# A change to a kernel

A Trainium2 kernel in Tile for eight cores. Each change is traced through the code before it is run; then its result is given, and at the end why.

## The inputs

From the reference program:

~~~python
kernel_name = 'mk_flamingo_gated_d2_seqx_r4_ef8174'
~~~

The reference program's inputs, by name, type and shape, before any split over the cores:

~~~text
x: bfloat16 [16, 112, 256]
ctx_1024: bfloat16 [16, 375, 256]
g_xattn: bfloat16 [2]
g_ffn: bfloat16 [2]
L0_xattn_ln_gamma: bfloat16 [256]
L0_xattn_ln_beta: bfloat16 [256]
L0_xattn_w_q: bfloat16 [256, 1024]
L0_xattn_w_kv: bfloat16 [256, 2048]
L0_xattn_w_out: bfloat16 [1024, 256]
L0_xattn_b_out: bfloat16 [256]
L0_xattn_gate: bfloat16 [1]
L0_ffn_w_freq_real: bfloat16 [256, 256]
L0_ffn_w_freq_imag: bfloat16 [256, 256]
L0_ffn_bias: bfloat16 [256]
L1_xattn_Wq: bfloat16 [256, 256]
L1_xattn_bq: bfloat16 [256]
L1_xattn_Wk: bfloat16 [256, 256]
L1_xattn_bk: bfloat16 [256]
L1_xattn_Wv: bfloat16 [256, 256]
L1_xattn_bv: bfloat16 [256]
L1_ffn_scale: bfloat16 [256]
L1_ffn_gate_w: bfloat16 [16, 256]
L1_ffn_gate_b: bfloat16 [16]
L1_ffn_mlp1_w: bfloat16 [16, 512, 256]
L1_ffn_mlp1_b: bfloat16 [16, 512]
L1_ffn_mlp2_w: bfloat16 [16, 256, 256]
L1_ffn_mlp2_b: bfloat16 [16, 256]
~~~

## The kernel

This version passes the check below.

~~~python
import ml_dtypes
import numpy as np
import concourse.bass as bass
from concourse import mybir
CORES = ("core_a", "core_b", "hbm")
BF = mybir.dt.bfloat16
F32 = mybir.dt.float32
FH = mybir.dt.float16
ALU = mybir.AluOpType
ACT = mybir.ActivationFunctionType
NB = 2
S = 112
D = 256
SK = 375
KC = 125
NC3 = 3
NH = 16
E = 16
EPS = 1e-5
def input_shard_spec():
    return {"x": (CORES, None, None), "ctx_1024": (CORES, None, None)}
def _dft_constants():
    n = np.arange(D)
    ang = 2 * np.pi * ((n[:, None] * n[None, :]) % D) / D
    c, s = np.cos(ang), np.sin(ang)
    return np.stack([c, s, -s], axis=1).astype(np.float16)
def kernel(tc, ins, outs):
    nc = tc.nc
    out = outs[0]
    V, SC, PL, PE, SP = nc.vector, nc.scalar, nc.gpsimd, nc.tensor, nc.sync
    dft_d = nc.inline_tensor(_dft_constants(), name="dft_consts")
    ident_d = nc.inline_tensor(np.eye(128).astype(ml_dtypes.bfloat16), name="ident_const")
    with (
        tc.sbuf_pool(name="cst", bufs=1) as cst,
        tc.sbuf_pool(name="wk", bufs=2) as wk,
        tc.psum_pool(name="psum", bufs=5) as psp,
        tc.psum_pool(name="psc", bufs=2) as psc,
        tc.psum_pool(name="psy", bufs=1) as psy,
    ):
        def ps(shape, dt=F32):
            return psp.tile(shape, dt, name="ps", tag="ps")
        def pc(shape, dt=F32):
            return psc.tile(shape, dt, name="pc", tag="pc")
        def ct(shape, dt, name):
            return cst.tile(shape, dt, name=name)
        def colvec(eng, name, dram):
            t = ct([128, 2], BF, name)
            with nc.allow_non_contiguous_dma(reason="small per-partition vector"):
                eng.dma_start(out=t[:], in_=dram[:].rearrange("(k p) -> p k", p=128))
            return t
        def bcast(eng, name, dram, n, parts):
            t = ct([parts, n], BF, name)
            eng.dma_start(out=t[:], in_=dram[:].unsqueeze(0).to_broadcast([parts, n]))
            return t
        ident = ct([128, 128], BF, "ident")
        ctx = ct([KC, NB * NC3, D], BF, "ctx")
        x = ct([S, NB, D], BF, "x")
        wq = ct([128, 2, 1024], BF, "wq")
        wkv = ct([128, 2, 2048], BF, "wkv")
        wout = ct([128, 8, D], BF, "wout")
        SC.dma_start(out=x[:], in_=ins["x"][:, :, :].rearrange("b p d -> p b d"))
        SP.dma_start(out=ident[:], in_=ident_d[:, :])
        SP.dma_start(out=ctx[:], in_=ins["ctx_1024"][:, :, :].rearrange("b (c p) d -> p (b c) d", p=KC))
        gamma = colvec(PL, "gamma", ins["L0_xattn_ln_gamma"])
        beta = colvec(PL, "beta", ins["L0_xattn_ln_beta"])
        SC.dma_start(out=wq[:], in_=ins["L0_xattn_w_q"][:, :].rearrange("(k p) n -> p k n", p=128))
        wkv_d = ins["L0_xattn_w_kv"][:, :].rearrange("(k p) n -> p k n", p=128)
        SP.dma_start(out=wkv[:, :, 0:512], in_=wkv_d[:, :, 0:512])
        SP.dma_start(out=wkv[:, :, 1024:1536], in_=wkv_d[:, :, 1024:1536])
        SP.dma_start(out=wkv[:, :, 512:1024], in_=wkv_d[:, :, 512:1024])
        SP.dma_start(out=wkv[:, :, 1536:2048], in_=wkv_d[:, :, 1536:2048])
        gx = bcast(SC, "gx", ins["g_xattn"], 2, 128)
        gf = bcast(SC, "gf", ins["g_ffn"], 2, 128)
        gt = bcast(SC, "gt", ins["L0_xattn_gate"], 1, 128)
        identh = ct([128, 128], FH, "identh")
        V.tensor_copy(out=identh[:], in_=ident[:])
        nhalf = ct([128, 2], F32, "nhalf")
        V.memset(nhalf[:], -0.5)
        qbd = ct([128, NB, 8, 2, S], FH, "qbd")
        V.memset(qbd[:], 0.0)
        v = ct([KC, NB, NC3, NH, 65], BF, "v")
        V.memset(v[:, :, :, :, 64:65], 1.0)
        v1 = ct([KC, NB, NC3, 257], BF, "v1")
        V.memset(v1[:, :, :, 256:257], 1.0)
        th = ct([128, 5], F32, "th")
        SC.activation(out=th[:, 0:2], in_=gx[:], func=ACT.Tanh)
        SC.activation(out=th[:, 2:4], in_=gf[:], func=ACT.Tanh)
        SC.activation(out=th[:, 4:5], in_=gt[:], func=ACT.Tanh)
        def stats(src):
            st = wk.tile([S, 6], F32, name="bnst")
            V.bn_stats(out=st[:], in_=src)
            mv = wk.tile([S, 2], F32, name="bnmv", bufs=4)
            V.bn_aggr(out=mv[:], in_=st[:])
            return mv
        def rsqrt(src):
            n = src.shape[-1]
            r = wk.tile([S, 2], F32, name="rstd", bufs=4)
            PL.tensor_tensor(out=r[:, 0:n], in0=src, in1=nhalf[0:S, 0:n], op=ALU.pow)
            return r
        def affine(src, a, b):
            t = wk.tile([S, 1], F32, name="veps", bufs=4)
            V.tensor_scalar(out=t[:], in0=src, scalar1=a, scalar2=b, op0=ALU.mult, op1=ALU.add)
            return t
        def normalize(dst, src, mv, r):
            V.tensor_scalar(out=dst, in0=src, scalar1=mv[:, 0:1], scalar2=r, op0=ALU.subtract, op1=ALU.mult)
        def transpose2(src, evac):
            p = pc([128, 2, S], FH)
            for kk in range(2):
                PE.transpose(out=p[:, kk, :], in_=src[:, kk * 128:(kk + 1) * 128], identity=identh[0:S, 0:S])
            evac(p)
        xnT = ct([128, 2, NB, S], FH, "xnT")
        for b in range(NB):
            mv = stats(x[:, b, :])
            ve = affine(mv[:, 1:2], 1.0 + EPS, EPS * EPS)
            r = rsqrt(ve[:])
            xn = wk.tile([S, D], FH, name="xn")
            normalize(xn[:], x[:, b, :], mv, r[:, 0:1])
            def ev(p, b=b):
                for kk in range(2):
                    V.tensor_scalar(out=xnT[:, kk, b, :], in0=p[:, kk, :], scalar1=gamma[:, kk:kk + 1],
                                    scalar2=beta[:, kk:kk + 1], op0=ALU.mult, op1=ALU.add)
            transpose2(xn, ev)
        ctxT = ct([128, 2, NB, SK], BF, "ctxT")
        for b in range(NB):
            for kk in range(2):
                p = ps([128, NC3, 128], BF)
                for c in range(NC3):
                    PE.transpose(out=p[:, c, 0:KC], in_=ctx[:, b * NC3 + c, kk * 128:(kk + 1) * 128],
                                 identity=ident[0:KC, 0:KC])
                cp = V.tensor_copy if kk else SC.copy
                cp(out=ctxT[:, kk, b, :].rearrange("p (c n) -> p c n", c=NC3), in_=p[:, :, 0:KC])
        for o2 in range(4):
            p = ps([128, 2, NB, S])
            for oo in range(2):
                oc = o2 * 2 + oo
                for kk in range(2):
                    PE.matmul(out=p[:, oo, :, :], lhsT=wq[:, kk, oc * 128:(oc + 1) * 128], rhs=xnT[:, kk, :, :],
                              start=kk == 0, stop=kk == 1)
            for hf in range(2):
                rows = slice(hf * 64, hf * 64 + 64)
                cp = V.tensor_copy if hf else SC.copy
                cp(out=qbd[rows, :, o2 * 2:o2 * 2 + 2, hf, :].rearrange("p b o s -> p o b s"), in_=p[rows, :, :, :])
        SP.dma_start(out=wout[:], in_=ins["L0_xattn_w_out"][:, :].rearrange("(k p) n -> p k n", p=128))
        bout = bcast(SP, "bout", ins["L0_xattn_b_out"], D, S)
        dft = ct([128, 2, 3, D], FH, "dft")
        wre = ct([128, 2, D], BF, "wre")
        wim = ct([128, 2, D], BF, "wim")
        SP.dma_start(out=dft[:], in_=dft_d[:, :, :].rearrange("(k p) t n -> p k t n", p=128))
        SP.dma_start(out=wre[:], in_=ins["L0_ffn_w_freq_real"][:, :].rearrange("(k p) n -> p k n", p=128))
        SP.dma_start(out=wim[:], in_=ins["L0_ffn_w_freq_imag"][:, :].rearrange("(k p) n -> p k n", p=128))
        l1wv = ct([128, 2, D], BF, "l1wv")
        SP.dma_start(out=l1wv[:], in_=ins["L1_xattn_Wv"][:, :].rearrange("(k p) n -> p k n", p=128))
        fbias = bcast(PL, "fbias", ins["L0_ffn_bias"], D, S)
        bq = colvec(PL, "bq", ins["L1_xattn_bq"])
        bv = bcast(PL, "bv", ins["L1_xattn_bv"], D, S)
        rsc = colvec(SP, "rsc", ins["L1_ffn_scale"])
        gw = ct([E, D], BF, "gw")
        SP.dma_start(out=gw[:], in_=ins["L1_ffn_gate_w"][:, :])
        b1 = ct([E, 512], BF, "b1")
        SP.dma_start(out=b1[:], in_=ins["L1_ffn_mlp1_b"][:, :])
        gbias = bcast(SP, "gbias", ins["L1_ffn_gate_b"], E, S)
        b2 = ct([128, D], BF, "b2")
        V.memset(b2[:], 0.0)
        SP.dma_start(out=b2[0:E, :], in_=ins["L1_ffn_mlp2_b"][:, :])
        l1wqT = ct([128, 2, D], BF, "l1wqT")
        SP.dma_start_transpose(out=l1wqT[:], in_=ins["L1_xattn_Wq"][:, :])
        l1wkT = ct([128, 2, D], BF, "l1wkT")
        SP.dma_start_transpose(out=l1wkT[:], in_=ins["L1_xattn_Wk"][:, :])
        EG = 4
        w1T, w2T = [], []
        w1d = ins["L1_ffn_mlp1_w"][:, :, :].rearrange("e i h -> (e i) h")
        w2d = ins["L1_ffn_mlp2_w"][:, :, :].rearrange("e h i -> (e h) i")
        for g in range(E // EG):
            t1 = ct([128, 2, EG * 512], BF, f"w1T{g}")
            SP.dma_start_transpose(out=t1[:], in_=w1d[g * EG * 512:(g + 1) * EG * 512, :])
            t2 = ct([128, 2, EG * 256], BF, f"w2T{g}")
            SP.dma_start_transpose(out=t2[:], in_=w2d[g * EG * 256:(g + 1) * EG * 256, :])
            w1T.append(t1)
            w2T.append(t2)
        c0 = ct([128, 1], F32, "c0")
        PL.tensor_tensor(out=c0[:], in0=th[:, 0:1], in1=th[:, 4:5], op=ALU.mult)
        c1, c2, c3 = th[:, 2:3], th[:, 1:2], th[:, 3:4]
        def scaled(name, src, c):
            t = ct([S, D], F32, name)
            PL.tensor_scalar(out=t[:], in0=src[:], scalar1=c[0:S, :], scalar2=None, op0=ALU.mult)
            return t
        bout_s = scaled("bout_s", bout, c0)
        xb0 = []
        for b in range(NB):
            t = ct([S, D], F32, f"xb0_{b}")
            PL.tensor_tensor(out=t[:], in0=x[:, b, :], in1=bout_s[:], op=ALU.add)
            xb0.append(t)
        fb_s = scaled("fb_s", fbias, c1)
        bv_s = scaled("bv_s", bv, c2)
        kT = ct([128, NB, 8, SK], FH, "kT")
        x1s, x1fs = [None] * NB, [None] * NB
        def attention(b):
            pT = wk.tile([KC, 8 * NC3 * 2 * S + 16], BF, name="pT", tag=f"pT{b}", bufs=1)
            V.memset(pT[:, 8 * NC3 * 2 * S:], 0.0)
            att = wk.tile([S, NH, 64], FH, name="att")
            def kproj(oc):
                p = ps([128, SK])
                for kk in range(2):
                    PE.matmul(out=p[:], lhsT=wkv[:, kk, oc * 128:(oc + 1) * 128], rhs=ctxT[:, kk, b, :],
                              start=kk == 0, stop=kk == 1)
                V.tensor_copy(out=kT[:, b, oc, :], in_=p[:])
            def vproj(i):
                hf, c = divmod(i, NC3)
                p = ps([KC, 8, 64])
                for kk in range(2):
                    PE.matmul(out=p[:], lhsT=ctxT[:, kk, b, c * KC:(c + 1) * KC],
                              rhs=wkv[:, kk, 1024 + hf * 512:1024 + (hf + 1) * 512], start=kk == 0, stop=kk == 1)
                cp = V.tensor_copy if i % 2 else SC.copy
                cp(out=v[:, b, c, hf * 8:hf * 8 + 8, 0:64], in_=p[:])
            def scores(u):
                p = ps([KC, 2, 2 * S])
                for t in range(2):
                    pr, c = divmod(u * 2 + t, NC3)
                    PE.matmul(out=p[:, t, :], lhsT=kT[:, b, pr, c * KC:(c + 1) * KC], rhs=qbd[:, b, pr, :, :],
                              start=True, stop=True)
                SC.activation(out=pT[:, u * 4 * S:(u + 1) * 4 * S], in_=p[:].rearrange("p a s -> p (a s)"),
                              func=ACT.Exp, scale=0.125)
            def values(g):
                p = ps([128, 4, 65])
                for hh in range(4):
                    h = g * 4 + hh
                    for c in range(NC3):
                        off = ((h // 2) * NC3 + c) * 2 * S + (h % 2) * S
                        PE.matmul(out=p[:, hh, :], lhsT=pT[:, off:off + 128], rhs=v[:, b, c, h, :],
                                  start=c == 0, stop=c == 2)
                rc = wk.tile([S, 4], F32, name="rc")
                V.reciprocal(out=rc[:], in_=p[0:S, :, 64])
                V.tensor_tensor(out=att[:, g * 4:g * 4 + 4, :], in0=p[0:S, :, 0:64],
                                in1=rc[:].unsqueeze(2).to_broadcast([S, 4, 64]), op=ALU.mult)
            kproj(0)
            kproj(1)
            for pr2 in range(4):
                for u in range(pr2 * 3, pr2 * 3 + 3):
                    scores(u)
                if pr2 < 3:
                    kproj(2 * pr2 + 2)
                    kproj(2 * pr2 + 3)
                if pr2 < 2:
                    for i in range(NC3):
                        vproj(pr2 * NC3 + i)
                if pr2:
                    values(pr2 - 1)
            values(3)
            attT = wk.tile([128, 8, S], FH, name="attT")
            af = att[:].rearrange("p h d -> p (h d)")
            for q in range(2):
                p = ps([128, 4, S], FH)
                for j in range(4):
                    jj = q * 4 + j
                    PE.transpose(out=p[:, j, :], in_=af[:, jj * 128:(jj + 1) * 128], identity=identh[0:S, 0:S])
                V.tensor_copy(out=attT[:, q * 4:q * 4 + 4, :], in_=p[:])
            p = ps([S, D])
            for j in range(8):
                PE.matmul(out=p[:], lhsT=attT[:, j, :], rhs=wout[:, j, :], start=j == 0, stop=j == 7)
            x1 = ct([S, D], F32, f"x1_{b}")
            V.scalar_tensor_tensor(out=x1[:], in0=p[:], scalar=c0[0:S, :], in1=xb0[b][:], op0=ALU.mult, op1=ALU.add)
            x1f = ct([S, D], F32, f"x1f_{b}")
            PL.tensor_tensor(out=x1f[:], in0=x1[:], in1=fb_s[:], op=ALU.add)
            x1s[b], x1fs[b] = x1, x1f
        arT = ct([128, 2, D], FH, "arT")
        aiT = ct([128, 2, D], FH, "aiT")
        mm = ct([128, 2, D], FH, "mm")
        wqk = ct([128, 2, D], FH, "wqk")
        bqk = ct([128, 2], F32, "bqk")
        gwT = ct([128, 2, E], BF, "gwT")
        b1T = ct([128, 4, E], F32, "b1T")
        b1m = ct([128, 4, E], F32, "b1m")
        def spectral_matrix():
            for oc in range(2):
                for dst, t0, t1 in ((arT, (wre, 0), (wim, 1)), (aiT, (wim, 0), (wre, 2))):
                    p = ps([128, D])
                    n = 0
                    for w, t in (t0, t1):
                        for kk in range(2):
                            PE.matmul(out=p[:], lhsT=w[:, kk, oc * 128:(oc + 1) * 128], rhs=dft[:, kk, t, :],
                                      start=n == 0, stop=n == 3)
                            n += 1
                    SC.copy(out=dst[:, oc, :], in_=p[:])
            for nk in range(2):
                p = ps([128, D])
                n = 0
                for a, t in ((arT, 0), (aiT, 2)):
                    for kk in range(2):
                        PE.matmul(out=p[:], lhsT=a[:, kk, nk * 128:(nk + 1) * 128], rhs=dft[:, kk, t, :],
                                  start=n == 0, stop=n == 3)
                        n += 1
                SC.mul(out=mm[:, nk, :], in_=p[:], mul=1.0 / D)
        def score_matrix():
            p = ps([128, 2, D])
            for oc in range(2):
                for kk in range(2):
                    PE.matmul(out=p[:, oc, :], lhsT=l1wqT[:, kk, oc * 128:(oc + 1) * 128], rhs=l1wkT[:, kk, :],
                              start=kk == 0, stop=kk == 1)
            SC.copy(out=wqk[:], in_=p[:])
            p = ps([128, 2])
            for oc in range(2):
                for kk in range(2):
                    PE.matmul(out=p[:, oc:oc + 1], lhsT=l1wkT[:, kk, oc * 128:(oc + 1) * 128], rhs=bq[:, kk:kk + 1],
                              start=kk == 0, stop=kk == 1)
            V.tensor_copy(out=bqk[:], in_=p[:])
        def keys_values(b):
            for c in range(NC3):
                p = ps([KC, D])
                for kk in range(2):
                    PE.matmul(out=p[:], lhsT=ctxT[:, kk, b, c * KC:(c + 1) * KC], rhs=l1wv[:, kk, :],
                              start=kk == 0, stop=kk == 1)
                SC.copy(out=v1[:, b, c, 0:256], in_=p[:])
        def small_transposes():
            p = ps([128, 6, E], BF)
            for kk in range(2):
                PE.transpose(out=p[:, kk, :], in_=gw[:, kk * 128:(kk + 1) * 128], identity=ident[0:E, 0:E])
            b1v = b1[:].rearrange("e (j i t) -> e j t i", j=2, t=2)
            for j in range(2):
                for t in range(2):
                    PE.transpose(out=p[:, 2 + j * 2 + t, :], in_=b1v[:, j, t, :], identity=ident[0:E, 0:E])
            V.tensor_copy(out=gwT[:], in_=p[:, 0:2, :])
            V.tensor_copy(out=b1T[:], in_=p[:, 2:6, :])
            V.tensor_scalar(out=b1m[:], in0=p[:, 2:6, :], scalar1=-7.0, scalar2=None, op0=ALU.add)
        tT = ct([128, 2, NB, S], FH, "tT")
        rT = ct([128, NB, S], BF, "rT")
        gbc = ct([128, NB, E, S], BF, "gbc")
        xrs = [None] * NB
        last_exp = [None] * NB
        last_pool = [None]
        def chain(b):
            mv = stats(x1s[b][:])
            ve = affine(mv[:, 1:2], 1.0, EPS)
            r = rsqrt(ve[:])
            xn = wk.tile([S, D], FH, name="xn")
            normalize(xn[:], x1s[b][:], mv, r[:, 0:1])
            nT = wk.tile([128, 2, S], FH, name="nT")
            transpose2(xn, lambda p: V.tensor_copy(out=nT[:], in_=p[:]))
            p = pc([S, D])
            for kk in range(2):
                PE.matmul(out=p[:], lhsT=nT[:, kk, :], rhs=mm[:, kk, :], start=kk == 0, stop=kk == 1)
            x2 = ct([S, D], F32, f"x2_{b}")
            V.scalar_tensor_tensor(out=x2[:], in0=p[:], scalar=c1[0:S, :], in1=x1fs[b][:], op0=ALU.mult, op1=ALU.add)
            x2v = ct([S, D], F32, f"x2v_{b}")
            PL.tensor_tensor(out=x2v[:], in0=x2[:], in1=bv_s[:], op=ALU.add)
            mv = stats(x2[:])
            ve = affine(mv[:, 1:2], 1.0, EPS)
            r = rsqrt(ve[:])
            xn = wk.tile([S, D], FH, name="xn")
            normalize(xn[:], x2[:], mv, r[:, 0:1])
            nT = wk.tile([128, 2, S], FH, name="nT")
            transpose2(xn, lambda p: V.tensor_copy(out=nT[:], in_=p[:]))
            q1T = wk.tile([128, 2, S], FH, name="q1T")
            p = pc([128, 2, S])
            for oc in range(2):
                for kk in range(2):
                    PE.matmul(out=p[:, oc, :], lhsT=wqk[:, kk, oc * 128:(oc + 1) * 128], rhs=nT[:, kk, :],
                              start=kk == 0, stop=kk == 1)
            for oc in range(2):
                V.tensor_scalar(out=q1T[:, oc, :], in0=p[:, oc, :], scalar1=bqk[:, oc:oc + 1], scalar2=None, op0=ALU.add)
            p = pc([KC, NC3, S])
            for c in range(NC3):
                for kk in range(2):
                    PE.matmul(out=p[:, c, :], lhsT=ctxT[:, kk, b, c * KC:(c + 1) * KC], rhs=q1T[:, kk, :],
                              start=kk == 0, stop=kk == 1)
            p1 = wk.tile([KC, NC3, S], BF, name="p1")
            last_exp[b] = SC.activation(out=p1[:], in_=p[:], func=ACT.Exp, scale=1.0 / 16.0)
            p = pc([S, 257])
            for c in range(NC3):
                PE.matmul(out=p[:], lhsT=p1[:, c, :], rhs=v1[:, b, c, :], start=c == 0, stop=c == 2)
            rc = wk.tile([S, 1], F32, name="rc1")
            V.reciprocal(out=rc[:], in_=p[:, 256:257])
            rc2 = wk.tile([S, 1], F32, name="rc2")
            V.tensor_tensor(out=rc2[:], in0=rc[:], in1=c2[0:S, :], op=ALU.mult)
            x3 = ct([S, D], F32, f"x3_{b}")
            V.scalar_tensor_tensor(out=x3[:], in0=p[:, 0:256], scalar=rc2[:], in1=x2v[:], op0=ALU.mult, op1=ALU.add)
            mv = stats(x3[:])
            ve2 = wk.tile([S, 2], F32, name="ve2")
            V.tensor_scalar(out=ve2[:, 0:1], in0=mv[:, 1:2], scalar1=1.0 + EPS, scalar2=EPS * EPS, op0=ALU.mult, op1=ALU.add)
            V.tensor_scalar(out=ve2[:, 1:2], in0=mv[:, 1:2], scalar1=1.0, scalar2=EPS, op0=ALU.mult, op1=ALU.add)
            r = rsqrt(ve2[:])
            xn = wk.tile([S, D], FH, name="xn")
            normalize(xn[:], x3[:], mv, r[:, 0:1])
            def ev(p):
                for kk in range(2):
                    V.tensor_scalar(out=tT[:, kk, b, :], in0=p[:, kk, :], scalar1=rsc[:, kk:kk + 1], scalar2=None, op0=ALU.mult)
            transpose2(xn, ev)
            p = pc([S, E])
            for kk in range(2):
                PE.matmul(out=p[:], lhsT=tT[:, kk, b, :], rhs=gwT[:, kk, :], start=kk == 0, stop=kk == 1)
            g = wk.tile([S, E], F32, name="glog")
            V.tensor_tensor(out=g[:], in0=p[:], in1=gbias[:], op=ALU.add)
            m8 = wk.tile([S, 8], F32, name="m8")
            V.max(out=m8[:], in_=g[:])
            gm = wk.tile([S, E], F32, name="gm")
            V.tensor_scalar(out=gm[:], in0=g[:], scalar1=m8[:, 0:1], scalar2=None, op0=ALU.subtract)
            ge = wk.tile([S, E], F32, name="ge")
            V.tensor_scalar(out=ge[:], in0=g[:], scalar1=m8[:, 3:4], scalar2=None, op0=ALU.is_ge)
            ex = wk.tile([S, E], F32, name="ex")
            last_exp[b] = SC.activation(out=ex[:], in_=gm[:], func=ACT.Exp)
            exm = wk.tile([S, E], F32, name="exm")
            sm = wk.tile([S, 1], F32, name="sm")
            V.scalar_tensor_tensor(out=exm[:], in0=ex[:], scalar=1.0, in1=ge[:], op0=ALU.mult, op1=ALU.mult, accum_out=sm[:])
            rs = wk.tile([S, 1], F32, name="rs")
            V.reciprocal(out=rs[:], in_=sm[:])
            rt = wk.tile([S, 128], BF, name="rt")
            V.memset(rt[:, E:], 0.0)
            V.tensor_scalar(out=rt[:, 0:E], in0=exm[:], scalar1=rs[:], scalar2=None, op0=ALU.mult)
            p = pc([128, S], BF)
            PE.transpose(out=p[:], in_=rt[:], identity=ident[0:S, 0:S])
            V.tensor_copy(out=rT[:, b, :], in_=p[:])
            for e4 in range(E // 4):
                p = pc([128, 4, S])
                for t in range(4):
                    e = e4 * 4 + t
                    PE.matmul(out=p[:, t, :], lhsT=ident[:, e:e + 1].to_broadcast([128, 128]), rhs=rT[:, b, :], start=True, stop=True)
                SC.mul(out=gbc[:, b, e4 * 4:e4 * 4 + 4, :], in_=p[:], mul=1.0 / 1.702)
            n3 = wk.tile([S, D], F32, name="n3")
            PL.tensor_scalar(out=n3[:], in0=x3[:], scalar1=mv[:, 0:1], scalar2=r[:, 1:2], op0=ALU.subtract, op1=ALU.mult)
            n3c = wk.tile([S, D], F32, name="n3c")
            PL.tensor_scalar(out=n3c[:], in0=n3[:], scalar1=c3[0:S, :], scalar2=None, op0=ALU.mult)
            xr = ct([S, D], F32, f"xr_{b}")
            PL.tensor_tensor(out=xr[:], in0=n3c[:], in1=x3[:], op=ALU.add)
            xrs[b] = xr
        yb = psy.tile([S, NB, D], F32, name="yb")
        ys = [yb[:, b, :] for b in range(NB)]
        left = [E] * NB
        def order_after(inst, first):
            tc.add_manual_dep(inst.ins, first.ins.name,
                              mybir.DependencyInfo(mybir.DependencyClass.NoSync, mybir.DependencyReason.DATA),
                              reason="one activation table set at a time")
        def expert(e, bs, silu):
            nb = len(bs)
            b0 = bs[0]
            n = nb * S
            w1 = w1T[e // EG][:].rearrange("p k (e i t) -> p k e t i", e=EG, t=2)
            w2 = w2T[e // EG][:].rearrange("p k (e h) -> p k e h", e=EG)
            el = e % EG
            if nb == 1:
                p = ps([128, 2, 2, n])
                hp = [p[:, 0, :, :], p[:, 1, :, :]]
            else:
                hp = [ps([128, 2, n])[:], ps([128, 2, n])[:]]
            for t in (1, 0):
                for j in range(2):
                    for kk in range(2):
                        PE.matmul(out=hp[t][:, j, :], lhsT=w1[:, kk, el, t, j * 128:(j + 1) * 128],
                                  rhs=tT[:, kk, b0:b0 + nb, :], start=kk == 0, stop=kk == 1)
            def wt(nm):
                return wk.tile([128, 2, n], BF, name=nm, bufs=3)[:]
            gl, li, sg, l1, s1, s2 = wt("gl"), wt("li"), wt("sg"), wt("l1"), wt("s1"), wt("s2")
            for j in range(2):
                SC.activation(out=li[:, j, :], in_=hp[1][:, j, :], func=ACT.Relu, bias=b1m[:, j * 2 + 1, e:e + 1])
            V.tensor_scalar(out=l1, in0=li, scalar1=0.0, scalar2=8.0, op0=ALU.min, op1=ALU.add)
            gb = gbc[:, b0:b0 + nb, e, :].unsqueeze(1).to_broadcast([128, 2, nb, S])
            last_pool[0] = PL.tensor_tensor(out=s1.rearrange("p j (b s) -> p j b s", b=nb), in0=l1.rearrange("p j (b s) -> p j b s", b=nb),
                             in1=gb, op=ALU.mult)
            for j in range(2):
                V.tensor_scalar(out=gl[:, j, :], in0=hp[0][:, j, :], scalar1=b1T[:, j * 2, e:e + 1], scalar2=7.0,
                                op0=ALU.add, op1=ALU.min)
            if silu:
                a = SC.activation(out=sg, in_=gl, func=ACT.Silu, scale=1.702)
                order_after(a, last_exp[NB - 1])
            else:
                th1, u = wt("th1"), wt("u")
                SC.activation(out=th1, in_=gl, func=ACT.Tanh, scale=0.851)
                V.tensor_scalar(out=u, in0=th1, scalar1=0.851, scalar2=0.851, op0=ALU.mult, op1=ALU.add)
                V.tensor_tensor(out=sg, in0=u, in1=gl, op=ALU.mult)
            V.tensor_tensor(out=s2, in0=sg, in1=s1, op=ALU.mult)
            for i, b in enumerate(bs):
                left[b] -= 1
                for j in range(2):
                    PE.matmul(out=ys[b], lhsT=s2[:, j, i * S:(i + 1) * S], rhs=w2[:, j, el, :],
                              start=False, stop=(left[b] == 0 and j == 1), skip_group_check=True)
        GROUPS = [list(range(8))]
        res = [ct([S, D], BF, f"res{b}") for b in range(NB)]
        every = [wk.tile([S, 8, D], BF, name=f"every{b}", tag=f"pT{b}", bufs=1) for b in range(NB)]
        def start_y(b):
            PE.matmul(out=ys[b], lhsT=rT[:, b, :], rhs=b2[:], start=False, stop=False, skip_group_check=True)
        def finish(b):
            V.scalar_tensor_tensor(out=res[b][:], in0=ys[b], scalar=c3[0:S, :], in1=xrs[b][:], op0=ALU.mult, op1=ALU.add)
        zz = ct([1, 640], BF, "zz")
        V.memset(zz[:], 0.0)
        PE.matmul(out=yb[:], lhsT=zz[:, 0:S], rhs=zz[:, 128:640], start=True, stop=False, skip_group_check=True)
        attention(0)
        spectral_matrix()
        score_matrix()
        keys_values(0)
        small_transposes()
        chain(0)
        attention(1)
        keys_values(1)
        chain(1)
        K = 8
        start_y(0)
        start_y(1)
        for e in range(K):
            expert(e, [0], False)
        tc.hold_ready_signals(GROUPS, last_pool[0].ins)
        with tc.collective(replica_groups=GROUPS, shared_outs=[t[:] for t in every], sems=NB) as cc:
            incs = []
            for e in range(K, E):
                expert(e, [0, 1], True)
            finish(0)
            incs.append(cc.remote_dma_broadcast_einops(every[0][:], res[0][:], remote_sem=cc.sems[0], repeat="R p f -> S p R f"))
            for e in range(K):
                expert(e, [1], True)
            finish(1)
            incs.append(cc.remote_dma_broadcast_einops(every[1][:], res[1][:], remote_sem=cc.sems[1], repeat="R p f -> S p R f"))
            for b in range(NB):
                cc.wait_inc(cc.sems[b], incs[b], acquire=[every[b][:]])
        for b in range(NB):
            SP.dma_start(out=out[:, :, :].rearrange("(r b) p d -> b p r d", b=NB)[b], in_=every[b][:])
~~~

## The check

Each version is built for the chip and then run in the instruction-level simulator with its race detector on. The run must end, and the outputs must be finite and agree with the reference within bounds. A version can fail by a data race, a semaphore race, a deadlock, NaN or inf, wrong values, a read of memory that it has not written, or a refusal by the build. The simulator fills memory that was never written with NaN and refuses most reads of bytes that still belong to an earlier tile. Tile gives a tile its slot at its first write; tiles of one tag take their slots in the order in which the code first writes them, while other ready work may be reordered; a deadlock over slots is found when the kernel is built. The race detector takes semaphore waits and drains, with what follows from them, as order. Queue order serves between TensorE's matmuls and transposes, except in the row-tile case below; on another engine it does not order a compute instruction's write after an earlier compute instruction's read, whatever the distance. It also counts as data races, when nothing orders them, two engines on one PSUM bank and 32-partition quadrant, reads included; two matmuls from different row tiles of one tiling mode into one bank and quadrant; and two Pool instructions in which different Q7 cores both read or both write the same 16 partitions, the cores being counted from each operand's start partition. A wait on an engine's compute instruction covers its earlier compute instructions. Most reads of SBUF or PSUM bytes last written under another tensor's name are refused, padding included.

## Change 1, to the kernel above

~~~diff
--- before.py
+++ after.py
@@ -41,8 +41,11 @@
             return psp.tile(shape, dt, name="ps", tag="ps")
         def pc(shape, dt=F32):
             return psc.tile(shape, dt, name="pc", tag="pc")
+        made = {}
         def ct(shape, dt, name):
-            return cst.tile(shape, dt, name=name)
+            if name not in made:
+                made[name] = cst.tile(shape, dt, name=name)
+            return made[name]
         def colvec(eng, name, dram):
             t = ct([128, 2], BF, name)
             with nc.allow_non_contiguous_dma(reason="small per-partition vector"):
@@ -495,6 +498,13 @@
         start_y(1)
         for e in range(K):
             expert(e, [0], False)
+        flg = ct([1, 1], mybir.dt.int32, "flg")
+        V.tensor_scalar(out=flg[:], in0=xrs[1][0:1, 0:1], scalar1=1e30, scalar2=None, op0=ALU.is_ge)
+        bad = nc.values_load(flg[:], min_val=0, max_val=1)
+        with tc.If(bad > 0):
+            sv = list(xrs), list(last_exp)
+            chain(1)
+            xrs[:], last_exp[:] = sv
         tc.hold_ready_signals(GROUPS, last_pool[0].ins)
         with tc.collective(replica_groups=GROUPS, shared_outs=[t[:] for t in every], sems=NB) as cc:
             incs = []
~~~

### Trace

1. Hunk 1 adds `made = {}` and makes `ct` return the earlier tile for a repeated name; it touches every tile of `cst`. Hunk 2, after the first eight experts, adds `flg` ([1,1] int32), a VectorE compare of `xrs[1][0:1, 0:1]` against 1e30, `nc.values_load`, and `tc.If(bad > 0)` around a second `chain(1)`, with `xrs` and `last_exp` saved and restored. It touches tags of `wk`, tag `pc`, and `x2_1`, `x2v_1`, `x3_1`, `xr_1`, `tT`, `rT`, `gbc`.

2. Does the cache merge two tiles that were separate? Names built in loops are `w1T{g}`, `w2T{g}`, `xb0_{b}`, `x1_{b}`, `x1f_{b}`, `x2_{b}`, `x2v_{b}`, `x3_{b}`, `xr_{b}`, `res{b}`, each with its own index. Fixed names such as `b1`, `b1T`, `b1m`, `bv`, `bv_s`, `v`, `v1` differ. `x1_0` and `xb0_0` differ too. Before hunk 2 no name repeats, so the cache changes nothing there.

3. In the second `chain(1)` the repeats are `x2_1`, `x2v_1`, `x3_1`, `xr_1`. Without the cache, a second tile of a one-slot tag would have displaced the first, and `finish(1)` would read the earlier `xr_1`. With it, the same objects return, so the bytes keep one name whichever branch runs.

4. Space. `cst`, padded to 32 B: through `ctxT` 47872; through `l1wkT` 59744; with `w1T` 32768 and `w2T` 16384, 108896; through `kT` 126048; through `gbc` 139264; twelve S by D fp32 tiles bring 151552; `res` and `zz` bring 153856. `wk`: both `pT` 21568, `att` 4096, `attT` 3584, six expert tags 16128, `th1` and `u` 2688, `n3` and `n3c` 4096, the rest 6208, so 58368. The sum is 212224. The Trainium skill's SBUF page gives about 208 KiB usable. `flg` pads to 32 B: 212256, with about 600 B left. The other repeated tiles use existing tags.

5. Operands. `V.tensor_scalar(out=flg[:], in0=xrs[1][0:1, 0:1], scalar1=1e30, ...)` has one SBUF fp32 input and an SBUF int32 output at partition 0; `is_ge` gives 0.0 or 1.0, which converts exactly. `xr_1` was written by `PL.tensor_tensor(out=xr[:], in0=n3c[:], in1=x3[:], ...)` in full, under that name. The Pool to VectorE edge is a traced tile dependency. `flg` is written before `values_load` reads it, and that value lies in [0, 1].

6. Which branch runs? `xr_1` is `x3` plus a gated normalized term, finite and far below 1e30, so `flg` is 0 and the body is skipped. Could something later read bytes that only the body writes? The body's `wk` and `pc` tiles are local to `chain`. The tiles read afterwards, `tT`, `rT`, `gbc`, `xr_1`, were filled by the first `chain(1)` under the same names.

7. Python state: the body rebinds `xrs[1]` and `last_exp[1]`. `sv = list(xrs), list(last_exp)` copies both, and `xrs[:], last_exp[:] = sv` restores. Thus `order_after(a, last_exp[NB - 1])` names the `Exp` that always runs, not one inside the branch. `last_pool[0]` is set only in `expert`, so `hold_ready_signals` still names the `s1` multiply of expert 7, before the branch.

8. Slots: can the body wait for ever? Its `pc` tiles cycle through two slots whose earlier holders finished in the first `chain(1)`; `xn` and `nT` have two slots, `rstd`, `veps` and `bnmv` four. Each holder's reads are inside the chain. `n3` and `n3c` end in the chain as well. No body tile waits for an expert after the branch.

9. PSUM: `yb` stays open over the branch in its own one-slot pool; two live tiles never share a bank. The body's `start=True` matmuls therefore clear bits in `pc` banks only. `start_y` and the first experts have written `ys[0]` and `ys[1]`, and nothing in the body touches them.

10. Waits over a skipped body: expert 8 reads `tT` for both batches, with the last traced writer inside the branch. The engine of that writer, VectorE, also wrote it in the first chain. Semaphore accounting at the join belongs to the conditional block and is not printed; the printed lines show no hand-made wait there. The branch precedes the collective, so no remote increment lies inside it.

11. Weighing: no certain fault appears. The riskiest new access is expert 8 reading `tT` and `gbc` after a skipped rewrite; both tiles are made once, outside `chain`, which closes the naming side, and the automatic dependencies close the ordering side. The forecast is a pass, with the residue in the join's bookkeeping and in the collective's hold across a block boundary.

Verdict before the run: it passes the check (chance of passing: 70 in 100).

### Result

The version passed the check.

## Why change 1 passed

A near version deadlocked:

~~~text
concourse.bass_interp.DeadlockException: Deadlock detected!
Tile xr_1_1434 (needed by I-1301, BassTileConditionalBlock from kernel.py::501) is waiting for a slot of tag 'xr_1' (without tag= or offset=, a tile's tag is its name) of pool 'cst' (bufs=1); all of that tag's slots are held by xr_1_1049.
If the tiles on a line above must be live at the same time, raise bufs= for their tag or give some of them another tag.
Core 0, ins I-1442, InstMatmult from kernel.py::446 deadlocked waiting for instruction I-1380, InstTensorScalarPtr from kernel.py::385 to complete in instruction I-1442
[cut]
~~~

From that version to this one:

~~~diff
--- before.py
+++ after.py
@@ -42,6 +42,9 @@
         def pc(shape, dt=F32):
             return psc.tile(shape, dt, name="pc", tag="pc")
+        made = {}
         def ct(shape, dt, name):
-            return cst.tile(shape, dt, name=name)
+            if name not in made:
+                made[name] = cst.tile(shape, dt, name=name)
+            return made[name]
         def colvec(eng, name, dram):
             t = ct([128, 2], BF, name)
~~~

The easiest place to break is the second `chain(1)` inside `tc.If(bad > 0)`. It calls `ct` again with the names `x2_1`, `x2v_1`, `x3_1` and `xr_1`, in a pool opened with `bufs=1`, where a tile's tag is its name. Without the cache each call makes a new tile, which needs the single slot of its tag at its first write.

For `xr_1` that slot cannot be freed in time. `sv = list(xrs), list(last_exp)` and `xrs[:], last_exp[:] = sv` put the first tile back, and `finish(1)` reads `xrs[1]` after the branch. The old tile must therefore outlive the block that needs its slot.

The near version's message names this: `xr_1_1434`, needed by the BassTileConditionalBlock I-1301, waits for the slot held by `xr_1_1049`. The block is scheduled as one unit, so it cannot start.

Here `return made[name]` gives back the earlier tile. The body rewrites `xr_1` in place, asks for no second slot, and `finish(1)` reads the same tile whether or not the branch ran. No `ct` name is used for two different buffers, so the cache merges nothing else. The deciding rule, one slot per tag at `bufs=1`, is stated by the message.

On a chip. No chip run of this version is shown, and a pass in the simulator leaves that open.

The trace in hindsight. The forecast was right. Step 3 decided it: without the cache a second tile on a one-slot tag, with `finish(1)` still reading the first. Its "would have displaced the first" is false: the message shows the second tile waiting for the slot for ever, with nothing displaced.

Step 10's "VectorE, also wrote it in the first chain" is true of `tT`, but `gbc`, named in step 11, is written by ScalarE. Step 6 lists `rT` among the tiles read after the branch, but `rT` is read only inside `chain` and by `start_y`, whose calls come before the branch.

Step 4's sum was not recounted in full here; the pass settles that the pools fit. Step 10 left the join's bookkeeping unseen and step 11 left the collective's hold open; the pass settles both for the simulator. The taken arm is not run if `flg` is 0, as step 6 argues from the finite `xr_1`.

To carry over. When a conditional block calls again a helper that makes tiles in a one-slot pool, check for each tag whether the earlier tile is still read after the block, and whether the helper returns that tile or asks for a new one.
